# A change to a kernel

A Trainium2 kernel in raw Bass. Each change is traced through the code before it is run; then its result is given, and at the end why.

## The inputs

From the reference program:

~~~python
kernel_name = 'mk_adaln_ffn_d1_seqx_r4_50c2d7'
_drawn_inputs = setup_inputs
def setup_inputs(seed: int=0):
    np.random.seed(seed)
    _w = jnp.asarray
    def _rec_inputs():
        import jax
        import jax.numpy as jnp
        _rk = jax.random.key(seed)
        x = -1.394e-06 + 0.9999 * jax.random.normal(jax.random.fold_in(_rk, 1), (16, 256, 512), jnp.float32)
        _lenS = 256 - jax.random.randint(jax.random.fold_in(_rk, 7), (16,), 0, max(1, 256 // 4) + 1, jnp.int32)
        _lenS2 = 256 - jax.random.randint(jax.random.fold_in(_rk, 8), (16,), 0, max(1, 256 // 4) + 1, jnp.int32)
        cond_2048 = -0.00499425 + 1.0058 * jax.random.normal(jax.random.fold_in(_rk, 11), (16, 512), jnp.float32)
        return (x, cond_2048)
    x, cond_2048 = _rec_inputs()
    def _L0_cond_setup():
        import jax, jax.numpy as jnp
        import numpy as np
        B, T, D = (16, 128, 512)
        key = jax.random.key(seed)
        k0, k1, k2, k3 = jax.random.split(key, 4)
        scale = 1.0 / np.sqrt(D)
        return {'initial_state': jax.random.normal(k0, (B, D), jnp.float32), 'inputs': jax.random.normal(k1, (B, T, D), jnp.float32), 'W_ih': jax.random.normal(k2, (D, 3 * D), jnp.float32) * scale, 'W_hh': jax.random.normal(k3, (D, 3 * D), jnp.float32) * scale, 'b_ih': jnp.zeros((3 * D,), jnp.float32), 'b_hh': jnp.zeros((3 * D,), jnp.float32)}
    _L0_cond_all = _L0_cond_setup()
    _L0_cond_in = {k: v for k, v in _L0_cond_all.items() if k in ('W_ih', 'W_hh', 'b_ih', 'b_hh')}
    del _L0_cond_all
    def _L0_ffn_setup():
        import jax, jax.numpy as jnp
        import numpy as np
        NUM_EXPERTS = 16
        C = 1.0
        key = jax.random.key(seed)
        k1, k2, k3 = jax.random.split(key, 3)
        b, s, h = (4, 512, 512)
        return {'x': jax.random.normal(k1, (b, s, h), dtype=jnp.float32), 'router_w': jax.random.normal(k2, (h, NUM_EXPERTS), dtype=jnp.float32) * 0.02, 'router_b': jnp.zeros((NUM_EXPERTS,), dtype=jnp.float32), 'expert_w': jax.random.normal(k3, (h, h), dtype=jnp.float32) * 0.02, 'expert_b': jnp.zeros((h,), dtype=jnp.float32)}
    _L0_ffn_all = _L0_ffn_setup()
    _L0_ffn_in = {k: v for k, v in _L0_ffn_all.items() if k in ('router_w', 'router_b', 'expert_w', 'expert_b')}
    del _L0_ffn_all
    return {'x': x, 'cond_2048': cond_2048, 'L0_cond_W_ih': _L0_cond_in['W_ih'], 'L0_cond_W_hh': _L0_cond_in['W_hh'], 'L0_cond_b_ih': _L0_cond_in['b_ih'], 'L0_cond_b_hh': _L0_cond_in['b_hh'], 'L0_ffn_router_w': _L0_ffn_in['router_w'], 'L0_ffn_router_b': _L0_ffn_in['router_b'], 'L0_ffn_expert_w': _L0_ffn_in['expert_w'], 'L0_ffn_expert_b': _L0_ffn_in['expert_b']}
def setup_inputs(seed=0):
    import zlib
    import numpy as np
    out = dict(_drawn_inputs(seed))
    spreads = {'L0_cond_b_ih': (0.0, 0.8),
     'L0_cond_b_hh': (0.0, 0.8),
     'L0_ffn_router_b': (0.0, 0.8),
     'L0_ffn_expert_b': (0.0, 0.718)}
    factors = {'cond_2048': 8.0, 'L0_cond_W_hh': 4.561, 'L0_ffn_router_w': 3.627}
    for name, (base, spread) in spreads.items():
        noise = np.random.default_rng([zlib.crc32(name.encode()), seed]).standard_normal(out[name].shape)
        drawn = base * np.exp(spread * noise) if base else spread * noise
        out[name] = jnp.asarray(drawn.astype(out[name].dtype))
    for name, factor in factors.items():
        out[name] = (out[name] * factor).astype(out[name].dtype)
    return out
~~~

## The kernel

This version passes the check below. Parts that the changes do not touch are left out, as marked.

~~~python
import concourse.bass as bass
from concourse import mybir
from contextlib import ExitStack
def gru_expert_choice_kernel(nc, x, cond, w_ih, w_hh, b_ih, b_hh, router_w, router_b, expert_w, expert_b, out):
    F32, F16, BF16, U16 = mybir.dt.float32, mybir.dt.float16, mybir.dt.bfloat16, mybir.dt.uint16
    ALU = mybir.AluOpType
    ACT = mybir.ActivationFunctionType
    AX = mybir.AxisListType
    B, T, D = x.shape
    NE = router_w.shape[1]
    P = 128
    Q = 32
    J = P // Q
    K = D // P
    KH = K // 2
    G = 3
    S = Q // B
    TT = P // B
    NT = T // TT
    NB = T // S
    CAP = (B * T) // NE
    NG = 4
    NI = P // NE
    QUAD = 4
    SEG = B * NG
    HC = KH * Q
    IN, R_, Z_, HN = 0, HC, 2 * HC, 3 * HC
    GC = 4 * HC
    PAIRS = 3
    GROUP = 2 * S
    GROUPS = T // GROUP
    UPPER_ROUNDS, LOWER_ROUNDS = 14 // 2, 16 // 2
# ... lines 33 to 37 left out
    IN_LOOP = 12
# ... lines 39 to 44 left out
    ROUTER_AT = {t: [(t // (QUAD * TT) - 1, kc) for kc in range(K) if (t // (QUAD * TT) - 1, kc) not in LATER]
                 for t in range(QUAD * TT, T, QUAD * TT)}
    ROUTER_AT.update({t: [chunk] for t, chunk in zip([t for t, i in SLOTS_AT.items() if SLOTS[i % len(SLOTS)] == 2], LATER)})
    ROUTER_ORDER = [0, 1, 3, 2, 5, 6, 4, 7]
    TAIL_PAIRS = 2
    PLAIN = IN_LOOP + 2 * TAIL_PAIRS
    TAIL_ORDER = [(0, "P5"), (1, "P5"), (0, "P1"), (1, "P1"), (0, "P2"), (0, "P6"), (1, "P2"), (1, "P6"),
                  (0, "P3"), (0, "P7"), (1, "P3"), (1, "P7"), (0, "P4"), (1, "P4")]
    TAIL_UNITS = 4 * len(TAIL_ORDER)
# ... lines 54 to 64 stand in the diff
    FAR = 8192.0
    SCALE = 2.0 ** 64
    BY_TOKEN = "p (b g t) -> p b g t"
    HALVES = [slice(0, D // 2), slice(D // 2, D)]
    FFN_LOADS = (3 + NI + K) * 16
    X_DMAS = J * S * 16
    x_blocks = x.rearrange("b (n r j) (k i c) -> n i r b (j k) c", j=J, r=S, k=K, i=J)
    x_rows = x.rearrange("b (n t) d -> n b t d", t=TT)
    out_rows = out.rearrange("b (n t) d -> n b t d", t=TT)
    ctx = ExitStack()
    with ctx:
        def sb(name, shape, dt=F32):
            return ctx.enter_context(nc.sbuf_tensor(name, shape, dt))
# ... lines 78 to 84 left out
        wr = sb("wr", [P, 2, K, Q])
# ... lines 86 to 88 left out
        zeros = sb("zeros", [P, SEG])
# ... lines 90 to 93 left out
        xS = sb("xS", [P, 2, 4, KH, 2, Q])
# ... lines 95 to 104 left out
        zT = [sb(f"zT{a}", [P, KH, Q]) for a in range(2)]
        nT = [sb(f"nT{a}", [P, KH, Q]) for a in range(2)]
# ... lines 107 to 114 left out
        ones = tile(NT - 4)[0:1, P:P + Q]
# ... lines 116 to 136 left out
        prefix_ends = columns_of_wih[:, (1 + G) * D + TT - 1:(2 + G) * D:TT]
        prefix_starts = columns_of_wih[:, (1 + G) * D - 1:(2 + G) * D - 1:TT]
        lower = free[7].bitcast(U16)[:, 0:D]
        junk = [free[9].bitcast(U16)[:, 0:D], free[10].bitcast(U16)[:, 0:D], free[11].bitcast(U16)[:, 0:D], free[8].bitcast(U16)[:, 0:D]]
        scores_by_expert = sb("scores_by_expert", [P, D])
        Sc = scores_by_expert[:, :]
        upper_bits = sb("upper_bits", [P, D], U16)
        upper = upper_bits[:, :]
        junk_first = sb("junk_first", [P, 3 * P], U16)
        by_token_scores = sb("by_token_scores", [P, P])
# ... lines 147 to 152 stand in the diff
        thr_upper = sb("thr_upper", [P, 1])
        thr_lower = sb("thr_lower", [P, 1])
        thr = sb("thr", [P, 1])
        target = sb("target", [P, 3])
        cand = sb("cand", [P, 3])
        steps = sb("steps", [P, 2, 6])
        base = sb("base", [P, 3])
        thr_away = sb("thr_away", [P, 1])
        beyond = sb("beyond", [P, 1])
        edge = sb("edge", [P, 1])
        cnt = sb("cnt", [P, 3], F16)
        cnt_beyond = sb("cnt_beyond", [P, 2], F16)
        cnt_first = sb("cnt_first", [P, NG, 3], F16)
        reached = sb("reached", [P, 3])
# ... lines 167 to 175 stand in the diff
        ffn_ps = pb("ffn_ps", [P, D])
# ... lines 177 to 184 stand in the diff
        def routed(*quads):
            return 1 + max(ROUTER_ORDER.index(quad) for quad in quads)
        tail_banks = [gates[2], gates[0]]
        tail_p5 = [left, right]
        def bank(n):
            return ffn_ring[(n - PLAIN - 1) % BANKS]
# ... lines 191 to 260 left out
        soft = sem("soft")
# ... lines 262 to 266 left out
        cnt_all = sem("cnt_all")
# ... lines 268 to 275 left out
        R_ready = sem("R_ready")
        R_summed = sem("R_summed")
# ... lines 278 to 284 left out
        ctx.enter_context(nc.allow_low_precision(reason="whole numbers of at most D, exact in float16"))
        block = ctx.enter_context(nc.Block())
        @block.sync
        def _(sp):
            def load_x(n):
                for i in range(J):
                    for r in range(S):
                        rows = slice(Q * i + B * r, Q * i + B * (r + 1))
                        sp.dma_start(x_in[rows, n % 2, :].rearrange("p (jk c) -> p jk c", c=Q),
# ... lines 294 to 304 left out
            for hi in range(2):
                sp.dma_start(wr[:, hi, :, hi * NE:(hi + 1) * NE],
# ... lines 307 to 324 left out
            rounds = UPPER_ROUNDS + LOWER_ROUNDS
# ... lines 326 to 339 left out
        def _(pool):
            step = 0
            def then_step(ins):
                nonlocal step
                step += 1
                ins.then_inc(masks_step, 1)
                pool.wait_ge(masks_step, step)
            def fill(out_, columns, p):
                return nc.gpsimd.affine_select(out=out_, in_=out_, pattern=[*[[0, c] for c in columns], [-1, NE]],
                                               compare_op=ALU.not_equal, fill=1.0, base=-p, channel_multiplier=1)
            nc.gpsimd.memset(ones, 1.0).then_inc(ones_ready, 1)
            then_step(nc.gpsimd.memset(ident, 0.0))
            nc.gpsimd.affine_select(out=ident, in_=ident, pattern=[[-1, P]], compare_op=ALU.not_equal, fill=1.0, base=0,
                                    channel_multiplier=1).then_inc(ident_ready, 1)
# ... lines 354 to 363 stand in the diff
                    if j + 1 < J:
# ... lines 365 to 370 stand in the diff
                                    fill=0.0, base=NE - 1, channel_multiplier=-1).then_inc(masks_ready, 1)
        @block.scalar
        def _(act):
            act.dma_start(bih[:, 0, :], b_ih.rearrange("(o g c) -> o g c", o=1, g=G)[:, 2]).then_inc(b_loaded, 16)
            act.dma_start(bih[:, 1:, :], b_ih.rearrange("(o g c) -> o g c", o=1, g=G)[:, 0:2]).then_inc(b_loaded, 16)
# ... lines 376 to 383 left out
            def begin_group(g):
                preset_hn(gates[2 * g % PAIRS][1], 1)
                preset_bank(gates[2 * g % PAIRS][0], 0).then_inc(first_preset, 1)
            def copy_p1(g):
                act.wait_ge(p1_done, g)
                first, second = gates[2 * g % PAIRS]
                nc.scalar.activation(second[:, IN:HN], first[:, IN:HN], ACT.Copy).then_inc(p1_copied, 1)
            def copy_p6(g):
                third, fourth = gates[(2 * g + 1) % PAIRS]
# ... lines 393 to 397 left out
                nc.scalar.activation(third[:, IN:HN], gates[2 * g % PAIRS][1][:, IN:HN], ACT.Copy).then_inc(p6_copied, 1)
            def take_p5(g):
                act.wait_ge(p5_done, g)
                nc.scalar.activation(p5[:, :], gates[(2 * g + 1) % PAIRS][1][:, IN:HN], ACT.Copy).then_inc(p5_taken, 1)
            def take_p7(g):
                act.wait_ge(p7_done, g)
                nc.scalar.activation(p7[:, :], gates[(2 * g + 1) % PAIRS][0][:, IN:HN], ACT.Copy).then_inc(p7_taken, 1)
            def tanh_rz(t, a):
                act.wait_ge(gh_done[a], t + 1)
                nc.scalar.activation(th[a][:, :, :].rearrange("p g c -> p (g c)"), gates[t // S % PAIRS][a][:, R_:HN], ACT.Tanh,
# ... lines 408 to 411 left out
            def preset_ffn(n):
                if n == PLAIN + 1:
                    act.wait_ge(shared_taken, TAIL_PAIRS)
                elif IN_LOOP <= n - BANKS < IN_PSUM:
                    act.wait_ge(ffn_stored, n - BANKS - IN_LOOP + 1)
                nc.scalar.activation(bank(n)[:, :], be[:, :], ACT.Copy).then_inc(ffn_preset, 1)
            def store_ffn(n):
                if n < PLAIN:
                    pair, second = (n - IN_LOOP) // 2, (n - IN_LOOP) % 2
                    act.wait_ge(tail_done, max(TAIL_ORDER.index((pair, p)) for p in (("P4", "P7") if second else ("P3", "P2"))) + 1)
                    act.wait_ge(tail_copied, TAIL_COPIES.index((pair, 2)) + 1)
                    source = tail_banks[pair][second]
                else:
                    act.wait_ge(ffn_done, n - PLAIN + 1)
                    source = bank(n)
                act.wait_ge(log_done, routed(n // QUAD))
                nc.scalar.activation(tile(n), source[:, :], ACT.Copy).then_inc(ffn_stored, 1)
# ... lines 429 to 447 left out
            def preset_right(of):
                nc.scalar.activation(right, of, ACT.Copy).then_inc(right_preset, 1)
# ... lines 450 to 491 left out
            for a in range(2):
                nc.scalar.activation(bias[:, a, :], gates[0][a][:, 0:GC], ACT.Copy).then_inc(bias_ready, 1)
            act.wait_ge(bias_ready, 2)
            for a in range(2):
                preset_bank(gates[1][a], a).then_inc(preset[a], 1)
# ... lines 497 to 532 left out
            preset_ffn(PLAIN)
# ... lines 534 to 541 left out
            def count_beyond(half, key):
                act.wait_ge(beyond_ready, half + 1)
                nc.scalar.activation(junk[3], key, ACT.Sign, bias=beyond[:, :],
                                     accum_out=cnt_beyond[:, half:half + 1]).then_inc(cnt_act, 1)
            for r in range(1, UPPER_ROUNDS + LOWER_ROUNDS + 1):
                if r == UPPER_ROUNDS + 1:
                    count_beyond(0, upper)
                    act.wait_ge(key_ready, NG + 1)
                if r == 1:
                    count_first_third(NG - 1)
                else:
                    count_third(r, upper if r <= UPPER_ROUNDS else lower)
# ... lines 554 to 579 stand in the diff
                if OUT_ORDER[i] >= IN_PSUM and OUT_ORDER[i] + BANKS < NT + 1:
                    act.wait_ge(out_ready, i + 1)
                    preset_ffn(OUT_ORDER[i] + BANKS)
                if i % 2:
                    act.wait_ge(out_ready, i + 1)
                    if i < NT - 1:
# ... lines 586 to 589 left out
        def _(pe):
            def by_tile(w, kc, a):
                return w[:, kc, 0:G, a * HC * J:(a + 1) * HC * J].rearrange("p g (k j c) -> p j g k c", j=J, c=Q)
            def project(q, a, kc):
                for j in range(J):
                    mm = nc.tensor.matmul(gates[q][a][Q * j:Q * (j + 1), IN:HN].rearrange("b (g k c) -> b g k c", g=G, k=KH),
                                          xT[:, 0, kc, Q * q:Q * (q + 1)], by_tile(wih, kc, a)[:, j],
                                          start=False, stop=(kc == K - 1), skip_group_check=True)
                return mm
            def product(ps, rows, columns):
                for k in range(KH):
                    for j in range(J):
                        mm = nc.tensor.matmul(ps[Q * j:Q * (j + 1), IN:HN].rearrange("b (g k c) -> b g k c", g=G, k=KH),
                                              rows(k), columns(k, j), start=False, stop=(k == KH - 1), skip_group_check=True)
                return mm
            def part(half, a):
                return lambda k, j: by_tile(wih, half * KH + k, a)[:, j]
            def t3(k, j):
                return wih[:, 0:G, G, k * HC * J:(k + 1) * HC * J].rearrange("p g (k j c) -> p j g k c", j=J, c=Q)[:, j]
            def w_sum(i):
                return lambda k, j: w_sums[:, i, k, :, :].rearrange("p g (k j c) -> p j g k c", j=J, c=Q)[:, j]
            def x_part(g, block, half):
                n, first = g // 2, (g % 2 * 2 + block) * Q
                return lambda k: xT[:, n % 2, half * KH + k, first:first + Q]
            def x_sum(g, i):
                return lambda k: xS[:, g // 2 % 2, i - 1, k, g % 2, :]
            def products(t):
                g, s = t // GROUP + 1, t % GROUP
                if s == 0 and g > 1:
                    pe.wait_ge(p7_added, g - 1)
                    product(gates[(2 * g - 1) % PAIRS][0], x_part(g - 1, 1, 1), w_sum(1))
                if g == GROUPS:
                    return
                first, second = gates[2 * g % PAIRS]
                third, fourth = gates[(2 * g + 1) % PAIRS]
# ... lines 625 to 644 left out
            def recurrent(t, a, kc):
                s = t % S
                rows = B if s == 0 else Q
                if t == 0:
                    columns = h0_t[:, kc * B:(kc + 1) * B]
                else:
                    end = PAD + (t - 1) // TT * D + (kc + 1) * P
                    columns = tok[:, end - rows * TT + (t - 1) % TT:end:TT]
                for j in range(J):
                    mm = nc.tensor.matmul(gates[t // S % PAIRS][a][Q * j:Q * j + rows, R_:GC].rearrange("b (g k c) -> b g k c", g=G, k=KH),
                                          columns, by_tile(whh, kc, a)[:, j],
                                          start=False, stop=(kc == K - 1), skip_group_check=True)
                if kc == K - 1:
                    mm.then_inc(gh_done[a], 1)
# ... lines 659 to 679 left out
            def pair_slot(i):
# ... lines 681 to 706 left out
                for u in range(sum(SLOTS[:at]), sum(SLOTS[:at + 1])):
# ... lines 708 to 710 left out
                    for j in range(J):
                        mm = nc.tensor.matmul((right if p % 2 else left)[Q * j:Q * (j + 1), cols],
                                              rows[:, k * P + Q * j:k * P + Q * (j + 1)], columns[:, k, cols],
                                              start=False, stop=(k == KH - 1), skip_group_check=True)
                mm.then_inc(slot_done, 1)
            def paired(unit):
# ... lines 717 to 723 left out
                if part == 0:
# ... lines 725 to 727 left out
                    elif p == "P1":
# ... lines 729 to 740 left out
                for j in range(J):
                    mm = nc.tensor.matmul(to[Q * j:Q * (j + 1), cols], rows[:, k * P + Q * j:k * P + Q * (j + 1)], columns[:, k, cols],
                                          start=False, stop=(k == KH - 1), skip_group_check=True)
                if part == 3:
                    mm.then_inc(tail_done, 1)
            unit = 0
            def expert(units, widest=1):
                nonlocal unit
                last = min(unit + units, TAIL_UNITS + (NT - 1 - PLAIN) * UNITS)
# ... lines 750 to 752 left out
                while unit < last:
                    n, kc, quarter = PLAIN + (unit - TAIL_UNITS) // UNITS, (unit - TAIL_UNITS) % UNITS // 4, unit % 4
# ... lines 755 to 757 left out
                    if kc == 0 and quarter == 0:
                        pe.wait_ge(ffn_preset, n - PLAIN + 1)
                    for j in range(J):
                        mm = nc.tensor.matmul(bank(n)[Q * j:Q * (j + 1), cols], tile(n)[:, kc * P + Q * j:kc * P + Q * (j + 1)],
                                              we[:, kc, cols], start=False, stop=(kc == K - 1), skip_group_check=True)
                    if kc == K - 1 and quarter + width == 4:
                        mm.then_inc(ffn_done, 1)
            def last_tile():
                n = NT - 1
                for half, cols in enumerate(HALVES):
                    pe.wait_ge(ffn_preset, n + half - PLAIN + 1)
                    for kc in range(K):
                        for j in range(J):
                            mm = nc.tensor.matmul(bank(n + half)[Q * j:Q * (j + 1), cols], tile(n)[:, kc * P + Q * j:kc * P + Q * (j + 1)],
                                                  we[:, kc, cols], start=False, stop=(kc == K - 1), skip_group_check=True)
                    mm.then_inc(last_done, 1)
            def router_last_step():
                for kc in range(K):
                    if kc % KH == 0:
                        pe.wait_ge(h_ready[kc // KH], T)
                    mm = nc.tensor.matmul(log_ps[P - Q:P, NG - 1, TT - 1:P:TT], wr[:, 1, kc, :],
                                          tile(NT - 1)[:, kc * P + TT - 1:(kc + 1) * P:TT],
                                          start=False, stop=(kc == K - 1), skip_group_check=True)
                mm.then_inc(log_done, 1)
            def router(t, quad, kc):
                g, hi = quad // 2, quad % 2
# ... lines 784 to 786 left out
                for j in range(J):
                    known = TT - 1 if quad * QUAD + j == NT - 1 else TT
                    mm = nc.tensor.matmul(log_ps[Q * j:Q * (j + 1), g, :].rearrange("e (b t) -> e b t", b=B)[:, :, 0:known],
                                          wr[:, hi, kc, :],
                                          tile(quad * QUAD + j)[:, kc * P:(kc + 1) * P].rearrange("p (b t) -> p b t", b=B)[:, :, 0:known],
                                          start=False, stop=(kc == K - 1), skip_group_check=True)
                if kc == K - 1 and quad < NT // QUAD - 1:
                    mm.then_inc(log_done, 1)
            def set_bits(ps):
                for j in range(J):
                    mm = nc.tensor.matmul(ps[Q * j:Q * (j + 1), :], zeros16[:, 0:Q], zeros16[:, :], start=True, stop=True,
                                          skip_group_check=True)
                return mm
            pe.wait_ge(zeros16_ready, 1)
            for ps in (ffn_ps, gates[2][0], gates[0][0], gates[0][1], gates[1][0], gates[1][1], gates[2][1],
# ... lines 802 to 805 left out
            for k in range(K):
                mm = nc.tensor.matmul(ffn_ps[:, k * P:(k + 1) * P], x_first[:, k * P:(k + 1) * P], ident,
                                      start=False, stop=True, skip_group_check=True)
            mm.then_inc(x_first_turned, 1)
            pe.wait_ge(h0_loaded, 16)
            for k in range(K):
                mm = nc.tensor.matmul(gates[2][0][:, k * B:(k + 1) * B], h0[:, k * P:(k + 1) * P], ident[0:B, 0:B],
                                      start=False, stop=True, skip_group_check=True)
            mm.then_inc(h0_turned, 1)
            pe.wait_ge(ones_ready, 1)
            pe.wait_ge(b_loaded, 3 * 16)
            for a in range(2):
                for b, first in ((bih, IN), (bhh, R_)):
                    for j in range(J):
                        mm = nc.tensor.matmul(gates[0][a][Q * j:Q * (j + 1), first:first + G * HC]
                                              .rearrange("b (g k c) -> b g k c", g=G, k=KH), ones,
                                              b[:, :, a * HC * J:(a + 1) * HC * J].rearrange("p g (k j c) -> p j g k c", j=J, c=Q)[:, j],
                                              start=False, stop=(b is bhh), skip_group_check=True)
            mm.then_inc(bias_summed, 1)
            pe.wait_ge(xT_ready, K)
            for q in range(2):
                for a in range(2):
                    pe.wait_ge(bias_ready if q == 0 else preset[a], a + 1 if q == 0 else 1)
                for kc in range(K):
                    pe.wait_ge(wih_turned, kc + 1)
                    for a in range(2):
                        mm = project(q, a, kc)
                    if q == 1 and kc == KH - 1:
                        mm.then_inc(plain_used, 1)
            pe.wait_ge(pad_cleared, 1)
            for t in range(T):
# ... lines 837 to 839 left out
                if t == QUAD * TT:
# ... lines 841 to 851 left out
                if t >= T - GROUP:
                    expert(LAST_UNITS[t % GROUP])
            expert(2)
            router_last_step()
            expert(SOFTMAX_UNITS)
            def sum_by_expert(ps, of, mask=same_expert):
                for j in range(J):
                    mm = nc.tensor.matmul(ps[Q * j:Q * (j + 1), :], mask[:, Q * j:Q * (j + 1)], of,
                                          start=True, stop=True, skip_group_check=True)
                return mm
            def sum_counts(r, third):
                pe.wait_ge(cnt_act, third - 1)
                pe.wait_ge(cnt_own, r - 1)
                sum_by_expert(cnt_ps, cnt[:, :]).then_inc(cnt_all, 1)
            def sum_beyond(half, counted):
                expert(BEYOND_UNITS[half][0], widest=4)
                pe.wait_ge(cnt_act, counted - 1)
                sum_by_expert(cnt_beyond_ps[half], cnt_beyond[:, half:half + 1]).then_inc(cnt_all, 1)
                expert(BEYOND_UNITS[half][1], widest=4)
            pe.wait_ge(masks_ready, 1)
            pe.wait_ge(log_taken, NG)
            for g in range(NG):
                pe.wait_ge(first_own, g + 1)
                pe.wait_ge(first_act, g + 1)
                for j in range(J):
                    mm = nc.tensor.matmul(cnt_ps[Q * j:Q * (j + 1), :], same_expert[:, Q * j:Q * (j + 1)], cnt_first[:, g, :],
                                          start=(g == 0), stop=(g == NG - 1), skip_group_check=True)
            mm.then_inc(cnt_all, 1)
            expert(ROUND_UNITS, widest=4)
            for r in range(2, UPPER_ROUNDS):
                sum_counts(r, r)
                expert(ROUND_UNITS, widest=4)
            sum_counts(UPPER_ROUNDS, UPPER_ROUNDS)
            sum_beyond(0, UPPER_ROUNDS + 1)
            for r in range(UPPER_ROUNDS + 1, UPPER_ROUNDS + LOWER_ROUNDS):
                sum_counts(r, r + 1)
                expert(ROUND_UNITS, widest=4)
# ... lines 889 to 896 stand in the diff
                pe.wait_ge(chosen_ready, i + 1)
                for j in range(J):
                    mm = nc.tensor.matmul(weight_ps[Q * j:Q * (j + 1), g * NI:(g + 1) * NI], chosen[:, g * P + Q * j:g * P + Q * (j + 1)],
                                          group_of[:, :], start=True, stop=True, skip_group_check=True)
                mm.then_inc(weight_done, 1)
# ... lines 902 to 904 left out
        def _(dve):
# ... lines 906 to 909 left out
            V.memset(zeros[:, :], 0.0)
            def turn_x(n, k):
                if k == 0:
                    dve.wait_ge(x_loaded[n % 2], (n + 1) // 2 * X_DMAS)
                V.transpose(xT[:, n % 2, k, :].rearrange("p (r j b) -> p j r b", r=S, j=J),
                            x_in[:, n % 2, :].rearrange("p (j k c) -> p k j c", j=J, k=K)[:, k]).then_inc(xT_ready, 1)
            def sum_x(n, i):
# ... lines 917 to 919 left out
                in0, in1, op = {1: (a21, a22, ALU.add), 2: (s1, a11, ALU.subtract), 3: (a11, a21, ALU.subtract),
                                4: (a12, s2, ALU.subtract)}[i]
# ... lines 922 to 926 left out
            def add_p5(g):
                dve.wait_ge(p5_taken, g)
                second = gates[2 * g % PAIRS][1]
                V.tensor_tensor(second[:, IN:HN], second[:, IN:HN], p5[:, :], ALU.add).then_inc(p5_added, 1)
            def add_p7(g):
                dve.wait_ge(p7_taken, g)
                fourth = gates[(2 * g + 1) % PAIRS][1]
                V.tensor_tensor(fourth[:, IN:HN], fourth[:, IN:HN], p7[:, :], ALU.add).then_inc(p7_added, 1)
            dve.wait_ge(x_first_turned, 1)
            for k in range(K):
                V.tensor_copy(xT[:, 0, k, :].rearrange("p (t b) -> p b t", t=TT),
                              ffn_ps[:, k * P:(k + 1) * P].rearrange("p (b t) -> p b t", b=B)).then_inc(xT_ready, 1)
            dve.wait_ge(h0_turned, 1)
            V.tensor_copy(h0_t, gates[2][0][:, 0:K * B]).then_inc(h0_ready, 1)
            dve.wait_ge(h0_ready, 1)
            V.tensor_scalar(half_h[:, :, :], h0_t.rearrange("p (k b) -> p k b", k=K), 0.5, None, ALU.mult).then_inc(half_h_ready, 1)
# ... lines 943 to 947 left out
            b11, b12, b21, b22 = (wih[:, half * KH:(half + 1) * KH, 0:G, a * HC * J:(a + 1) * HC * J]
# ... lines 949 to 951 left out
            V.tensor_tensor(T3, b22, b12, ALU.subtract).then_inc(w_summed, 1)
            dve.wait_ge(w_summed, 1)
            V.tensor_tensor(w_sums[:, 0], T3, b11, ALU.add).then_inc(w_summed, 1)
            dve.wait_ge(w_summed, 2)
            V.tensor_tensor(w_sums[:, 1], b21, w_sums[:, 0], ALU.subtract).then_inc(w_summed, 1)
            dve.wait_ge(plain_used, 1)
            V.tensor_tensor(b12, b12, b11, ALU.subtract).then_inc(w_summed, 1)
# ... lines 959 to 961 left out
            V.tensor_tensor(bias[:, 1, IN:HN], bias[:, 1, IN:HN], bias[:, 0, IN:HN], ALU.subtract).then_inc(bias_turned, 1)
            def step(t):
                s = t % S
                rows = slice(s * B, (s + 1) * B)
                ps = gates[t // S % PAIRS]
                by_chunk = tile(t // TT).rearrange("p (k b t) -> p k b t", k=K, t=TT)[:, :, :, t % TT]
                chunks = [slice(a * KH, (a + 1) * KH) for a in range(2)]
                def take_r(a):
                    dve.wait_ge(th_ready[a], t + 1)
                    V.scalar_tensor_tensor(u[a][:, :], th[a][:, 0, :], 1.0, ps[a][:, HN:GC], ALU.add, ALU.mult).then_inc(u_ready[a], 1)
                def add_in(a):
                    dve.wait_ge(u_ready[a], t + 1)
                    V.scalar_tensor_tensor(v[a][:, :], u[a][:, :], 0.5, ps[a][:, IN:R_], ALU.mult, ALU.add).then_inc(v_ready[a], 1)
                def turn_z(a):
                    V.transpose(zT[a][:, :, :].rearrange("p k q -> p (k q)"), th[a][:, 1, :]).then_inc(zT_ready[a], 1)
                def take_z(a):
                    dve.wait_ge(zT_ready[a], t + 1)
                    dve.wait_ge(half_h_ready, t + 1)
                    V.scalar_tensor_tensor(z_h[a][:, :, :], zT[a][:, :, rows], 1.0, half_h[:, chunks[a], :], ALU.add, ALU.mult)
# ... lines 981 to 983 left out
                def take_n(a):
                    dve.wait_ge(nT_ready[a], t + 1)
                    V.scalar_tensor_tensor(new_n[a][:, :, :], zT[a][:, :, rows], 1.0, nT[a][:, :, rows],
                                           ALU.subtract, ALU.mult).then_inc(new_n_ready[a], 1)
                def new_state(a):
                    dve.wait_ge(new_n_ready[a], t + 1)
                    V.scalar_tensor_tensor(by_chunk[:, chunks[a]], new_n[a][:, :, :], -0.5, z_h[a][:, :, :],
                                           ALU.mult, ALU.add).then_inc(h_ready[a], 1)
# ... lines 992 to 1006 left out
                if t + 1 < T:
                    V.tensor_scalar(half_h[:, :, :], by_chunk, 0.5, None, ALU.mult).then_inc(half_h_ready, 1)
            def sum_we(i):
                b11, b12, b21, b22 = we[:, KH:K, 0:D // 2], we[:, KH:K, D // 2:D], we[:, 0:KH, 0:D // 2], we[:, 0:KH, D // 2:D]
                t1, t2, t3, t4 = (we_sums[:, c, :, :] for c in range(4))
                if i == 0:
                    dve.wait_ge(ffn_w_loaded, FFN_LOADS)
                    V.tensor_tensor(be_more, be[:, D // 2:D], be[:, 0:D // 2], ALU.subtract).then_inc(be_ready, 1)
# ... lines 1015 to 1017 left out
                V.tensor_tensor(out_, in0, in1, ALU.subtract).then_inc(we_summed, 1)
            def sum_tok(pair, i):
# ... lines 1020 to 1026 left out
                out_, in0, in1, op = [(s1, a21, a22, ALU.add), (s2, s1, a11, ALU.subtract), (s3, a11, a21, ALU.subtract),
                                      (s4, a12, s2, ALU.subtract)][i]
                V.tensor_tensor(out_, in0, in1, op).then_inc(tok_summed, 1)
            def sum_tail(pair, i):
# ... lines 1031 to 1037 left out
                out_, in0, in1, op = [(s3, a11, a21, ALU.subtract), (a21, a21, a22, ALU.add), (s2, a21, a11, ALU.subtract),
                                      (s4, a12, s2, ALU.subtract)][i]
                V.tensor_tensor(out_, in0, in1, op).then_inc(tail_summed, 1)
            def add_half(out_, in0, half, done, taken):
                dve.wait_ge(slot_done, done)
                dve.wait_ge(half_taken, taken)
                V.tensor_tensor(out_, in0, half, ALU.add).then_inc(half_added, 1)
# ... lines 1045 to 1054 left out
            def mark(ins):
                nonlocal chain
                chain += 1
                ins.then_inc(soft, 1)
                return chain
            def link(ins):
                mark(ins)
                dve.wait_ge(soft, chain)
            def soften(g, i):
                cols = slice(g * P, (g + 1) * P)
                def by_row(of):
                    return of[:, :].unsqueeze(2).broadcast_to([P, P // NE, NE])
                if chain:
                    dve.wait_ge(soft, chain)
# ... lines 1069 to 1071 left out
                if i == 1:
                    dve.wait_ge(log_taken, g + 1)
                    mark(V.tensor_reduce(row[:, :], scores, AX.X, ALU.max))
                if i == 2:
                    V.tensor_tensor(scores, scores, by_row(row), ALU.subtract).then_inc(shifted, 1)
                if i == 3:
                    dve.wait_ge(soft_exp, g + 1)
                    mark(V.tensor_reduce(row[:, :], scores, AX.X, ALU.add))
                if i == 4:
                    mark(V.reciprocal(row_inv[:, :], row[:, :]))
                if i == 5:
                    mark(V.tensor_tensor(scores, scores, by_row(row_inv), ALU.mult))
                if i == 6:
                    link(V.transpose(Sc[:, cols], by_token_scores[:, :]))
                    V.tensor_copy(upper[:, cols], S_halves[:, cols, 1]).then_inc(key_ready, 1)
            def count_first(g, c):
# ... lines 1088 to 1090 left out
                count = V.tensor_scalar(junk_first[:, (c + 1) * P:(c + 2) * P], upper[:, cols], cand[:, c:c + 1], None, ALU.is_ge,
                                        ALU.add, accum_out=cnt_first[:, g, c:c + 1])
# ... lines 1093 to 1100 left out
                    V.memset(steps[:, 0, 3 + c:4 + c], (unit, unit, -unit)[c])
                    last = V.memset(cand[:, c:c + 1], (unit, 2 * unit, 0.5 - 3 * unit)[c])
                last.then_inc(cand_ready, 1)
            V.memset(target[:, 0:2], float(CAP))
            V.memset(target[:, 2:3], float(2 * CAP - B * T))
            start_search(thr_upper, UPPER_ROUNDS)
# ... lines 1107 to 1113 stand in the diff
                if n + 1 < NT and 0 <= at < 2:
                    turn_x(n + 1, 2 * at)
                    turn_x(n + 1, 2 * at + 1)
                if n + 1 < NT and n == 0 and 2 <= at < 4:
                    sum_x(n + 1, 2 * at - 3)
                    sum_x(n + 1, 2 * at - 2)
# ... lines 1120 to 1126 left out
                if TT + 4 <= t < TT + 8:
                    sum_we(t - TT - 4)
# ... lines 1129 to 1133 left out
                if 2 * TT <= t < 2 * TT + 4:
                    sum_tok(0, t - 2 * TT)
# ... lines 1136 to 1149 left out
            def count(key):
                for c in range(2):
                    last = V.tensor_scalar(junk[c], key, cand[:, c:c + 1], None, ALU.is_ge, ALU.add,
                                           accum_out=cnt[:, c:c + 1])
                last.then_inc(cnt_own, 1)
            def prepare(thr_part, new, moved):
                V.tensor_scalar(thr_away[:, :], thr_part[:, :], -1.0, 0.5, ALU.mult, ALU.add).then_inc(thr_turned, 1)
                V.tensor_scalar(steps[:, 1 - new, :], steps[:, new, :], 0.25, None, ALU.mult)
                V.scalar_tensor_tensor(base[:, 0:2], steps[:, new, 0:2], 0.25, thr_part[:, :].broadcast_to([P, 2]),
                                       ALU.mult, ALU.add)
                dve.wait_ge(thr_turned, moved + 1)
                V.scalar_tensor_tensor(base[:, 2:3], steps[:, new, 2:3], 0.25, thr_away[:, :], ALU.mult, ALU.add)
            def reach(r, moved):
                dve.wait_ge(cnt_all, r)
                V.scalar_tensor_tensor(reached[:, :], cnt_ps[:, 0:3], 1.0, target[:, :], ALU.mult, ALU.is_ge,
                                       accum_out=n_reached[:, :]).then_inc(reached_ready, 1)
                dve.wait_ge(reached_ready, moved + 1)
            def move(out_, thr_part, last_steps):
                V.scalar_tensor_tensor(out_, steps[:, last_steps, 3:4], n_reached[:, :], thr_part[:, :],
                                       ALU.mult, ALU.add).then_inc(thr_moved, 1)
            def refine(r, moved, thr_part, key, new, turned):
                reach(r, moved)
                V.scalar_tensor_tensor(cand[:, :], steps[:, 1 - new, 3:6], n_reached[:, :],
                                       base[:, :], ALU.mult, ALU.add).then_inc(cand_ready, 1)
                move(thr_part[:, :], thr_part, 1 - new)
                dve.wait_ge(cand_ready, moved + 2)
                count(key)
# ... lines 1177 to 1183 stand in the diff
                V.scalar_tensor_tensor(beyond[:, :], steps[:, last_steps, 5:6], n_reached[:, :], beyond[:, :],
                                       ALU.mult, ALU.add).then_inc(beyond_ready, 1)
            def start_beyond(turned):
                dve.wait_ge(thr_turned, turned)
                link(V.tensor_scalar(beyond[:, :], thr_away[:, :], -1.0, None, ALU.add))
            start_beyond(UPPER_ROUNDS)
            reach(UPPER_ROUNDS, UPPER_ROUNDS - 1)
            move(thr_upper[:, :], thr_upper, 0)
            move_beyond(0)
            dve.wait_ge(thr_moved, UPPER_ROUNDS)
            V.scalar_tensor_tensor(lower, upper, thr_upper[:, :], S_halves[:, :, 0], ALU.is_equal, ALU.mult)\
                .then_inc(key_ready, 1)
            V.tensor_copy(thr[:, :].bitcast(U16)[:, 1:2], thr_upper[:, :])
# ... lines 1197 to 1203 stand in the diff
            N = float(B * T)
            dve.wait_ge(cnt_all, UPPER_ROUNDS + 1)
            above_half = cnt_beyond_ps[0]
            V.tensor_scalar(target[:, 0:2], above_half.broadcast_to([P, 2]), -0.5, CAP - 0.5 * N, ALU.mult, ALU.add)
            V.tensor_scalar(target[:, 2:3], above_half, -1.0, 2 * CAP - 2 * N, ALU.mult, ALU.add)
            target_set = mark(V.tensor_scalar(need_base[:, :], above_half, -0.5, CAP - N, ALU.mult, ALU.add))
# ... lines 1210 to 1216 stand in the diff
            refine(ALL_ROUNDS, ALL_ROUNDS - 2, thr_lower, lower, 1, ALL_ROUNDS - 1)
            start_beyond(ALL_ROUNDS)
            reach(ALL_ROUNDS + 1, ALL_ROUNDS - 1)
            move(thr[:, :].bitcast(U16)[:, 0:1], thr_lower, 1)
            move_beyond(1)
            dve.wait_ge(thr_moved, ALL_ROUNDS)
            V.tensor_scalar(edge[:, :], thr[:, :], -SCALE, None, ALU.mult).then_inc(edge_ready, 1)
# ... lines 1224 to 1243 stand in the diff
            fits_set = {}
            def compare(g):
                fits_set[g] = mark(V.tensor_tensor(fits[:, :, g], ranks[:, :, g],
                                                   fit_by_token[:, :, g].unsqueeze(2).broadcast_to([P, B, TT]), ALU.is_le))
            def choose(g):
                dve.wait_ge(soft, fits_set[g])
                cols = slice(g * P, (g + 1) * P)
                V.tensor_tensor(chosen[:, cols].rearrange("p (b t) -> p b t", b=B),
                                Sc[:, cols].rearrange("p (b t) -> p b t", b=B), fits[:, :, g],
                                ALU.mult).then_inc(chosen_ready, 1)
            def take_weights(places):
                dve.wait_ge(weight_done, places.stop)
                g = min(QUARTERS[places])
                link(V.tensor_copy(weight[:, g:g + 2, :], weight_ps.rearrange("p (g i) -> p g i", g=NG)[:, g:g + 2, :]))
# ... lines 1258 to 1260 left out
            def merge(n):
                half = xs_tile(n)[:, D // 2:D]
                dve.wait_ge(shared_taken, TAIL_PAIRS)
                V.scalar_tensor_tensor(half, shared[:, (n - IN_LOOP) // 2, :], weight_of(n), half, ALU.mult, ALU.add).then_inc(merged, 1)
            def add_x(i):
                n = OUT_ORDER[i]
                if i + 1 < NT and IN_LOOP <= OUT_ORDER[i + 1] < PLAIN:
                    merge(OUT_ORDER[i + 1])
                if IN_LOOP <= n < PLAIN:
                    dve.wait_ge(merged, n - IN_LOOP + 1)
                if IN_LOOP <= n < IN_PSUM:
                    dve.wait_ge(ffn_stored, n - IN_LOOP + 1)
                elif n >= IN_PSUM:
                    dve.wait_ge(ffn_done, n - PLAIN + 1)
                V.scalar_tensor_tensor(result(n), result(n) if n < IN_PSUM else bank(n)[:, :], weight_of(n),
                                       xs_tile(n),
                                       ALU.mult, ALU.add).then_inc(out_ready, 1)
# ... lines 1278 to 1291 left out
            for half, cols in enumerate(HALVES):
                dve.wait_ge(last_done, half + 1)
                V.scalar_tensor_tensor(xs_tile(NT - 1)[:, cols], bank(NT - 1 + half)[:, cols], weight[:, NG - 1, NI - 1:NI],
                                       xs_tile(NT - 1)[:, cols], ALU.mult, ALU.add).then_inc(out_ready, 1)
# ... lines 1296 to 1313 left out
~~~

## The check

Each version is built for the chip and then run in the instruction-level simulator with its race detector on. The run must end, and the outputs must be finite and agree with the reference within bounds. A version can fail by a data race, a semaphore race, a deadlock, NaN or inf, wrong values, a read of memory that it has not written, or a refusal by the build. The simulator fills memory that was never written with NaN and refuses most reads of bytes that still belong to an earlier tile.

## Change 1, to the kernel above

~~~diff
--- before.py
+++ after.py
@@ -54,11 +54,11 @@
     TAIL_COPIES = [(0, 0), (1, 0), (0, 1), (1, 1), (0, 2), (1, 2)]
     TAIL_SUMS_AT = [190, 191, 198, 199, 214, 215, 222, 223]
     BANKS = 6
-    LAST_UNITS, SOFTMAX_UNITS, ROUND_UNITS = [3, 6, 4, 5], 17, 9
-    BEYOND_UNITS, TIE_UNITS = [[7, 5], [8, 6]], [8, 6]
+    LAST_UNITS, SOFTMAX_UNITS, ROUND_UNITS = [3, 6, 4, 5], 17, 10
+    BEYOND_UNITS, TIE_UNITS = [[7, 5], [8, 2]], [6, 6]
     EVACUATED = 9
     IN_PSUM = IN_LOOP + EVACUATED
-    PSUM_PLACES = [0, 1, 2, 4, 9, 14, 19, 23, 28, 30, 31]
+    PSUM_PLACES = [0, 1, 2, 3, 7, 12, 17, 22, 27, 30, 31]
     stored_tiles, psum_tiles = iter(range(IN_PSUM)), iter(range(IN_PSUM, NT))
     OUT_ORDER = [next(psum_tiles if i in PSUM_PLACES else stored_tiles) for i in range(NT)]
     QUARTERS = [2, 3, 0, 1]
@@ -147,6 +147,7 @@
         scores = by_token_scores[:, :].rearrange("p (n e) -> p n e", e=NE)
         same_expert = sb("same_expert", [P, P], F16)
         before = sb("before", [P, P], F16)
+        behind = sb("behind", [P, P], F16)
         group_of = sb("group_of", [P, NI])
         row = sb("row", [P, P // NE])
         row_inv = sb("row_inv", [P, P // NE])
@@ -167,9 +168,8 @@
         n_reached = sb("n_reached", [P, 1])
         need_base = sb("need_base", [P, 1])
         need = sb("need", [P, 1])
-        R = sb("R", [P, SEG], F16)
-        others = sb("others", [P, 1 + SEG])
-        scan_b = sb("scan_b", [P, SEG])
+        R_padded = sb("R_padded", [P, 1 + SEG], F16)
+        R, R_earlier = R_padded[:, 1:], R_padded[:, 0:SEG]
         fit = sb("fit", [P, SEG])
         weight = sb("weight", [P, NG, NI])
         gates = [[pb(f"gates{pair}{a}", [P, D]) for a in range(2)] for pair in range(PAIRS)]
@@ -177,8 +177,7 @@
         log_ps = pb("log_ps", [P, NG, P])
         ffn_ring = [ffn_ps, gates[2][0], gates[2][1], gates[0][0], gates[0][1], gates[1][0]]
         cnt_ps = log_ps[:, 0, 0:3]
-        R_total_ps = gates[1][1][:, 0:SEG]
-        R_before_ps = gates[1][1][:, SEG:2 * SEG]
+        ties_ps = gates[1][1][:, 0:SEG]
         weight_ps = gates[1][1][:, 2 * SEG:2 * SEG + NG * NI]
         cnt_beyond_ps = [gates[1][1][:, 2 * SEG + NG * NI:2 * SEG + NG * NI + 1], log_ps[:, 0, 3:4]]
         left, right = ffn_ps[:, 0:D // 2], ffn_ps[:, D // 2:D]
@@ -354,10 +353,12 @@
             nc.gpsimd.memset(tok[:, 0:PAD], 0.0).then_inc(pad_cleared, 1)
             then_step(nc.gpsimd.memset(same_expert[:, :], 0.0))
             then_step(nc.gpsimd.memset(before[:, :], 0.0))
+            then_step(nc.gpsimd.memset(behind[:, :], 0.0))
             then_step(nc.gpsimd.memset(group_of[:, :], 1.0))
             for i in range(NI):
                 then_step(fill(same_expert[:, :], [NI], NE * i))
             by_group = before[:, :].rearrange("p (j h e) -> p j h e", j=J, h=2)
+            by_group_behind = behind[:, :].rearrange("p (j h e) -> p j h e", j=J, h=2)
             for j in range(J):
                 for hi in range(2):
                     p = Q * j + NE * hi
@@ -365,6 +366,10 @@
                         then_step(fill(by_group[:, j + 1:, hi, :], [J - 1 - j], p))
                     if hi == 0:
                         then_step(fill(by_group[:, :, 1, :], [J], p))
+                    if j:
+                        then_step(fill(by_group_behind[:, 0:j, hi, :], [j], p))
+                    if hi == 1:
+                        then_step(fill(by_group_behind[:, :, 0, :], [J], p))
             then_step(nc.gpsimd.affine_select(out=group_of[:, :], in_=group_of[:, :], pattern=[[-NE, NI]],
                                               compare_op=ALU.is_ge, fill=0.0, base=0, channel_multiplier=1))
             nc.gpsimd.affine_select(out=group_of[:, :], in_=group_of[:, :], pattern=[[NE, NI]], compare_op=ALU.is_ge,
@@ -554,26 +559,26 @@
                 if r <= TAIL_PAIRS:
                     copy_tail(r - 1, 2)
                     take_p5_of(r - 1)
-                elif r % 2 and r <= 11:
+                elif r % 2 and r <= 9:
                     preset_ffn(PLAIN + r // 2)
                 elif r <= 10:
                     store_ffn(IN_LOOP + r // 2 - 2)
+                    if r == 10:
+                        preset_ffn(PLAIN + BANKS - 1)
+                elif r == 11:
+                    store_ffn(PLAIN)
                 elif r == 12:
-                    store_ffn(PLAIN)
                     preset_ffn(PLAIN + BANKS)
+                    store_ffn(PLAIN + 1)
                 elif r == 13:
-                    store_ffn(PLAIN + 1)
-                elif r == 14:
                     preset_ffn(PLAIN + BANKS + 1)
                 else:
-                    store_ffn(PLAIN + 2)
-                    preset_ffn(PLAIN + BANKS + 2)
+                    store_ffn(PLAIN + r - 12)
+                    preset_ffn(PLAIN + BANKS + r - 12)
+            count_beyond(1, lower)
             act.wait_ge(edge_ready, 1)
             nc.scalar.activation(side.rearrange(BY_TOKEN, b=B, g=NG), Sc.rearrange("p (g b t) -> p b g t", g=NG, b=B), ACT.Sign,
                                  bias=edge[:, :], scale=SCALE).then_inc(side_ready, 1)
-            count_beyond(1, lower)
-            store_ffn(IN_PSUM - 2)
-            preset_ffn(IN_PSUM + BANKS - 2)
             store_ffn(IN_PSUM - 1)
             preset_ffn(IN_PSUM + BANKS - 1)
             for i in range(NT):
@@ -889,8 +894,11 @@
             sum_counts(UPPER_ROUNDS + LOWER_ROUNDS, UPPER_ROUNDS + LOWER_ROUNDS + 1)
             sum_beyond(1, UPPER_ROUNDS + LOWER_ROUNDS + 2)
             pe.wait_ge(R_ready, 1)
-            sum_by_expert(R_total_ps, R[:, :])
-            sum_by_expert(R_before_ps, R[:, :], before).then_inc(R_summed, 1)
+            for j in range(J):
+                for mask, of in ((behind, R_earlier), (before, R)):
+                    mm = nc.tensor.matmul(ties_ps[Q * j:Q * (j + 1), :], mask[:, Q * j:Q * (j + 1)], of,
+                                          start=(mask is behind), stop=(mask is before), skip_group_check=True)
+            mm.then_inc(R_summed, 1)
             for i, g in enumerate(QUARTERS):
                 if i % 2 == 0:
                     expert(TIE_UNITS[i // 2], widest=4)
@@ -1107,7 +1115,7 @@
             for t in range(T):
                 n, tt = t // TT, t % TT
                 step(t)
-                if t == 2 * TT:
+                if t == 3 * TT - 2:
                     dve.wait_ge(ffn_w_loaded, FFN_LOADS)
                     V.tensor_scalar(log_ps[:, :, :], log_ps[:, :, :], br[:, 0:1], None, ALU.add).then_inc(log_biased, 1)
                 at = tt - 2 if n == 0 else tt
@@ -1177,7 +1185,7 @@
                 dve.wait_ge(thr_moved, moved + 1)
                 prepare(thr_part, new, turned)
             prepare(thr_upper, 0, 0)
-            with dve.Fori(0, (UPPER_ROUNDS - 1) // 2) as q:
+            for q in range((UPPER_ROUNDS - 1) // 2):
                 refine(q * 2 + 1, q * 2, thr_upper, upper, 1, q * 2 + 1)
                 refine(q * 2 + 2, q * 2 + 1, thr_upper, upper, 0, q * 2 + 2)
             def move_beyond(last_steps):
@@ -1197,7 +1205,7 @@
             dve.wait_ge(beyond_ready, 1)
             start_search(thr_lower, LOWER_ROUNDS)
             V.memset(no_prefix, 0.0)
-            V.memset(others[:, 0:1], 0.0)
+            V.memset(R_padded[:, 0:1], 0.0)
             dve.wait_ge(cand_ready, UPPER_ROUNDS + 1)
             dve.wait_ge(key_ready, NG + 1)
             count(lower)
@@ -1210,7 +1218,7 @@
             prepare(thr_lower, 0, UPPER_ROUNDS)
             dve.wait_ge(soft, target_set)
             LOW = UPPER_ROUNDS + 2
-            with dve.Fori(0, (LOWER_ROUNDS - 1) // 2) as q:
+            for q in range((LOWER_ROUNDS - 1) // 2):
                 refine(q * 2 + LOW, q * 2 + UPPER_ROUNDS, thr_lower, lower, 1, q * 2 + UPPER_ROUNDS + 1)
                 refine(q * 2 + LOW + 1, q * 2 + UPPER_ROUNDS + 1, thr_lower, lower, 0, q * 2 + UPPER_ROUNDS + 2)
             ALL_ROUNDS = UPPER_ROUNDS + LOWER_ROUNDS
@@ -1224,20 +1232,19 @@
             S_by_token = Sc.rearrange("p (g b t) -> p b g t", g=NG, b=B)
             link(V.tensor_scalar(tie.rearrange(BY_TOKEN, b=B, g=NG), S_by_token, thr[:, :], None, ALU.is_equal))
             link(V.tensor_tensor_scan(prefix, tie, zeros16[:, :], 0.0, ALU.add, ALU.add))
-            V.tensor_tensor(R[:, :], prefix_ends, prefix_starts, ALU.subtract).then_inc(R_ready, 1)
+            V.tensor_tensor(R, prefix_ends, prefix_starts, ALU.subtract).then_inc(R_ready, 1)
             dve.wait_ge(side_ready, 1)
             mark(V.scalar_tensor_tensor(rank, side, -FAR, prefix, ALU.mult, ALU.add))
             dve.wait_ge(cnt_all, ALL_ROUNDS + 2)
-            mark(V.tensor_scalar(need[:, :], cnt_beyond_ps[1], -0.5, need_base[:, :], ALU.mult, ALU.add))
+            need_set = mark(V.tensor_scalar(need[:, :], cnt_beyond_ps[1], -0.5, need_base[:, :], ALU.mult, ALU.add))
             for p in range(4):
                 dve.wait_ge(xs_loaded[p], 8 * 16)
             dve.wait_ge(half_taken, IN_LOOP // 2 * 4)
             dve.wait_ge(half_added, IN_LOOP // 2 * 3)
             dve.wait_ge(R_ready, 1)
             dve.wait_ge(R_summed, 1)
-            link(V.tensor_tensor(others[:, 1:], R_total_ps, R[:, :], ALU.subtract))
-            link(V.tensor_tensor_scan(scan_b[:, :], zeros[:, :], others[:, 0:SEG], need[:, 0:1], ALU.add, ALU.subtract))
-            link(V.tensor_tensor(fit[:, :], scan_b[:, :], R_before_ps, ALU.subtract))
+            dve.wait_ge(soft, need_set)
+            link(V.tensor_tensor_scan(fit[:, :], zeros[:, :], ties_ps, need[:, 0:1], ALU.add, ALU.subtract))
             fits = prefix.rearrange(BY_TOKEN, b=B, g=NG)
             ranks = rank.rearrange(BY_TOKEN, b=B, g=NG)
             fit_by_token = fit[:, :].rearrange("p (b g) -> p b g", b=B)
~~~

### Trace

1. Hunks in order.
 - Constants: `ROUND_UNITS` 9→10, `BEYOND_UNITS[1]`, `TIE_UNITS`, `PSUM_PLACES`.
 - New SBUF `behind` [128,128] F16. `R`, `others`, `scan_b` give way to `R_padded` [128,65] F16 with views `R` and `R_earlier`.
 - PSUM: `ties_ps` in `gates[1][1]` columns 0:64 replaces two regions.
 - Pool: memset and fills of `behind`, on `masks_step`.
 - Scalar: stores and presets of rounds 9 to 15 move; `count_beyond(1, lower)` goes before `side`.
 - PE: `behind` and `before` products accumulate into `ties_ps`.
 - Vector: the `log_ps` bias moves from t=16 to t=22, two `Fori` loops become Python loops, and one scan replaces subtract, scan, subtract.

2. Space. `behind` adds 256 B and `R_padded` 130 B; `R` 128 B, `others` 260 B and `scan_b` 256 B go. The total shrinks.

3. PE units. The printed constants give 3+6+4+5+2+17 = 37, and `expert(SLOTS[0])` at `t == T - GROUP - 2` adds 3: 40 before the rounds. Round 1 ends at 50 and rounds 2 to 6 at 60, 70, 80, 90, 100. `sum_beyond(0)` goes to 107, waits for `cnt_act`, then goes to 112. Rounds 8 to 14 end at 122, 132, ..., 182. `sum_beyond(1)` goes to 190, then 192. The ties go to 198 and 204. `UNITS` is set in left-out lines; `kc` is `% UNITS // 4` and K=4, which gives 16. Tile n then starts at unit 56+16(n-16) and ends 16 later.

4. Does PE need a preset that Scalar issues only after waiting for PE? Starts: tile 17 at 72 (round 4), 18 at 88 (round 5), 19 at 104 (before `cnt_act` 7), 20 at 120 (round 8), 21 at 136 (round 10), 22 at 152 (round 12), 23 at 168 (round 13), 24 at 184 (before `cnt_act` 16), 25 at 200 (second tie slice). Scalar presets 17, 18, 19, 20 at r=3, 5, 7, 9; 21 at r=10; 22 at 12; 23 at 13; 24 at 14; 25 at 15. Each comes after the `count_third` of its own round and before the next count, so PE can always get it. Tile 20 is the tight one: PE wants it in round 8, and Scalar supplies it at r=9, after a `count_third` that needs only PE's sum 8; tile 21 is wanted in round 10, and `if r == 10: preset_ffn(PLAIN + BANKS - 1)` supplies it there. Preset order is 16, 17, ..., 26, as `n - PLAIN + 1` assumes.

5. Are the presets' own waits met? Preset n, for 18 to 26, waits `ffn_stored >= n-17`. Stores: 12, 13, 14, 15 at r=4, 6, 8, 10; 16 at 11; 17 at 12; 18 at 14; 19 at 15; 20 after the loop. Preset 21 needs 4, and store 15 stands just before it. Preset 22 needs 5: store 16 at r=11. Preset 23 needs 6: store 17 at r=12. Presets 24 and 25 follow stores 18 and 19 in their branch, and 26 follows 20. Bank reuse matches: bank 21 is `gates[0][1]`, the source of store 15; bank 22 is `gates[1][0]`, that of tile 16.

6. Can the earlier stores block? Store 16 needs unit 72, done in round 4. Store 17 needs 88, done in round 5. Store 18 needs 104, store 19 needs 120, store 20 needs 136; PE is past all of them by then. The last tail unit, 55, and tile 16's first unit run in round 2. Tile 16's preset precedes the rounds (`preset_ffn(PLAIN)`). The inner waits of `copy_tail` and `paired` are left out. Scalar issues its r=2 copies without needing the r=3 count, and PE has already issued sum 2 before these units.

7. `OUT_ORDER`: 11 PSUM places for tiles 21 to 31 and 21 for tiles 0 to 20. It reads 21, 22, 23, 24, 0, 1, 2, 25, 3, 4, 5, 6, 26, 7, ..., with 27 at 17, 28 at 22, 29 at 27, then 30, 31. Presets 27 to 30 follow places 0 to 3, 31 follows place 7, 32 follows place 12: ascending. Place 3 is now tile 24, ending at unit 200. PE reaches 204 before it waits for the third `chosen_ready`, so even an `add_x(3)` ahead of that choice would not lock. Tile 24 belongs to quarter 3, in the first weight pair. Tiles 12 to 15 stand at 19, 20, 21, 23, so `merged` counts in order. The interleaving of `take_weights` with `add_x` is left out.

8. Is `behind` the complement of `before`? `fill` writes 1 where partition = p+e. `before` maps row (j,hi) to columns j'>j with equal hi, and hi 0 to half 1. `behind` maps row (j,hi) to `0:j` with equal hi, and hi 1 to half 0. Together with self they make `same_expert`. Shapes: [128,j,16] with pattern [[0,j],[-1,16]], and [128,4,16] with [[0,4],[-1,16]]; both agree. Each fill is followed by its `masks_step` wait, and `masks_ready` comes after all of them.

9. Algebra. The old value was need − Σ_{s'<s}(total−own)[s'] − before[s]. The new scan subtracts, for every s' ≤ s, before·R[s'] + behind·R[s'−1]. The sum is Σ_{s'≤s} before + Σ_{s'<s} behind, which is Σ_{s'<s}(before+behind) + before[s]. They are equal. Column 0 of `R_padded` is 0, as s=0 requires. Counts are at most 8 per segment, exact in F16, and the accumulation is fp32.

10. Accumulation in `ties_ps`. For each j, `behind` has `start=True` and `before` has `start=False`, on the same columns and quadrant. The Trainium skill's PSUM page says a first matmul clears only the bits of its bank in the quadrants written, and one without the flag adds where the bit is set. The next j touches another quadrant. Data in `cnt_beyond_ps[0]`, column 160, is not altered, and Vector reads it before raising `R_ready`.

11. Does anyone order the memset of `R_padded[:, 0:1]` before PE's read? It carries no increment. It is followed by `dve.wait_ge(cand_ready, UPPER_ROUNDS + 1)`, many counts, and `R_ready` on a later Vector instruction. ScalarE, VectorE and GpSimdE queues are strict FIFO in the Trainium skill's PSUM page, but that concerns issue. A completion chain also exists: later `cnt_own` increments are raised by instructions well behind it, like column 0 of `cnt`, whose only signal is the second count's increment. Between the memset and `R` lie links that wait for completion of still later Vector work. The DVE page says a next instruction starts after the pipe empties unless it is not held; all these start at partition 0, so that rule alone does not give the order. The wait on PE's sums after `cnt_own` separates them by whole rounds. This closes with a small residue.

12. Scan operands. `zeros` is in SBUF and `ties_ps` is the sole PSUM tensor input, within the one-PSUM-input limit; the scalar `need` is SBUF fp32. `dve.wait_ge(soft, need_set)` covers `need`, `R_summed` covers `ties_ps`, and the `link` afterwards also covers `rank`. `R` starts at byte 2, a multiple of the F16 size, so the alignment is legal. PE does not touch `gates[1][1]` again until `chosen_ready`, which follows `fit`.

13. Scalar order. `count_beyond(1)` needs `beyond_ready` 2, from `move_beyond(1)`, ahead of `edge`. `cnt_act` reaches 16 as PE's wait wants. `side` then raises `side_ready`, and Vector waits for it before `rank`. In neither order did `side` share bytes with `lower` or `junk[3]`.

14. Unrolled loops. q=0, 1, 2 gives r=1 to 6, and r=9 to 14 with LOW=9; `refine(15, 13, ...)` follows. `thr_turned` waits rise 2, 3, ..., 7. At an old back edge (new=0 then new=1), `steps[:, 0]` is rewritten only after `cand_ready` and `thr_moved` waits; `base` is read after `reached_ready`. This matches the hand-over inside the old body with parity swapped.

15. `log_ps` bias at t=22. Router work starts at t=32 (`QUAD * TT`); Vector's t=22 needs nothing from there. PE's wait for `log_biased` is in left-out lines.

16. Weighing. Schedule, banks, masks and algebra all close. The riskiest new access is PE's read of `R_padded[:, 0:1]`, closed by `R_ready` after rounds of waited Vector work. Left-out lines around `take_weights` and `paired` leave some doubt. The forecast is a pass.

Verdict before the run: it passes the check (chance of passing: 88 in 100).

### Result

The version passed the check.

## Why change 1 passed

A near version failed with a data race:

~~~text
RaceCondition: Single-core race (core 0)
READ(need) without proper synchronization with prior op WRITE(need) which is DVE instruction #4502, but this READ is only synchronized with DVE instructions through #4500.
Prior Instruction I-27257 : DVE TensorScalarPtr wait:S[cnt_all]>=17 out=[dt.float32@need_set:[[1, 128], [1, 1]]] in=[dt.float32@log_ps_set+3:[[512, 128], [1, 1]], -0.5, dt.float32@need_base_set:[[1, 128], [1, 1]]] op0=AluOpType.mult reverse0=False op1=AluOpType.add reverse1=False apply_transpose=False is_tensor_scalar_addr=False is_scalar_tensor_tensor=False is_tensor_tensor_scan=False negate_second_output=False  update:S[soft]++1
[cut]
~~~

From that version to this one:

~~~diff
--- before.py
+++ after.py
@@ -1237,5 +1237,5 @@
             mark(V.scalar_tensor_tensor(rank, side, -FAR, prefix, ALU.mult, ALU.add))
             dve.wait_ge(cnt_all, ALL_ROUNDS + 2)
-            mark(V.tensor_scalar(need[:, :], cnt_beyond_ps[1], -0.5, need_base[:, :], ALU.mult, ALU.add))
+            need_set = mark(V.tensor_scalar(need[:, :], cnt_beyond_ps[1], -0.5, need_base[:, :], ALU.mult, ALU.add))
             for p in range(4):
                 dve.wait_ge(xs_loaded[p], 8 * 16)
@@ -1244,4 +1244,5 @@
             dve.wait_ge(R_ready, 1)
             dve.wait_ge(R_summed, 1)
+            dve.wait_ge(soft, need_set)
             link(V.tensor_tensor_scan(fit[:, :], zeros[:, :], ties_ps, need[:, 0:1], ALU.add, ALU.subtract))
             fits = prefix.rearrange(BY_TOKEN, b=B, g=NG)
~~~

The easiest place to break was the operand `need[:, 0:1]` of the new scan. In the kernel before the change, a `link(...)` subtract into `others` stood between the write of `need` and the scan. `link` waits for `soft` to reach the newest `chain`, so it also covered the earlier `mark` on `need`. The change removes that subtract, and the scan becomes the next Vector instruction after the write.

The added lines restore the order: `need_set = mark(...)` keeps the count, and `dve.wait_ge(soft, need_set)` holds the scan until that write has completed. The other waits in between do not do this. `half_taken`, `half_added`, `R_ready`, `R_summed` and `xs_loaded` are raised by other instructions, none of which is ordered after that write.

The near version differs only in these lines. Its message names a READ(need) not ordered after WRITE(need), DVE instruction #4502, a TensorScalarPtr that updates `soft`, with synchronization only through #4500. The reader's id is cut, but the scan is the likely reader. The message says that this read is without proper synchronization with the write, and the Trainium skill's Vector engine page agrees that the DRAIN after every Vector op does not make a same-engine read after a write safe: here, with the scan next after the write, a wait or an explicit drain is needed.

On a chip. No chip run of this version is shown, and a pass in the simulator leaves that open.

The trace in hindsight. The forecast was right. Step 12 decided it: "`dve.wait_ge(soft, need_set)` covers `need`" names the closing line. Step 16 is false in "The riskiest new access is PE's read of `R_padded[:, 0:1]`"; the near version shows it was the scan's read of `need`. Step 1 is false in "rounds 9 to 15 move": round 9 still presets tile 20, and only rounds 10 to 15 change. Step 11 weighed pipe rules, but the chain that it names also gives the order: `cnt_own` is raised after the memset, PE waits for it before it raises `cnt_all`, and Vector waits for `cnt_all` in `reach` before it writes `R` and raises `R_ready`; the pass settles that doubt for the simulator only. Steps 3 to 7 rest partly on left-out lines: the value of `UNITS`, the inner waits of `paired` and `copy_tail`, and the order of `take_weights` against `add_x`. Step 15 rests on an unseen wait for `log_biased`. The result settles these for the simulator.

To carry over. When a change removes a linked Vector instruction that stood between a small scalar write and its reader, check that a wait or an explicit drain still covers that write before the reader, through the writer's own semaphore count or a later one, even on the same engine.
